# A change to a kernel

A Trainium2 kernel in raw Bass. Each change is traced through the code before it is run; then its result is given, and at the end why.

## The inputs

From the reference program:

~~~python
kernel_name = 'mk_decoder_preln_d2_seqx_r4_c517d3'
~~~

The reference program's inputs, by name, type and shape:

~~~text
x: float32 [16, 112, 256]
ctx_1024: float32 [16, 375, 256]
mask_Bx1x1xS2_bk0: bool [16, 1, 1, 375]
L0_attn_W_qkvf: float32 [1024, 256]
L0_attn_W_conv: float32 [16, 16, 4]
L0_attn_W_proj: float32 [256, 256]
L0_attn_W_ff1: float32 [256, 1024]
L0_attn_W_ff2: float32 [1024, 256]
L0_attn_ln1_g: float32 [256]
L0_attn_ln1_b: float32 [256]
L0_attn_ln2_g: float32 [256]
L0_attn_ln2_b: float32 [256]
L0_xattn_Wq: float32 [256, 256]
L0_xattn_bq: float32 [256]
L0_xattn_Wk: float32 [256, 256]
L0_xattn_bk: float32 [256]
L0_xattn_Wv: float32 [256, 256]
L0_xattn_bv: float32 [256]
L0_xattn_Wo: float32 [256, 256]
L0_xattn_bo: float32 [256]
L0_xattn_m_k: float32 [1, 64, 256]
L0_xattn_m_v: float32 [1, 64, 256]
L0_ffn_router_w: float32 [8, 256]
L0_ffn_w_fc: float32 [8, 1024, 256]
L0_ffn_w_proj: float32 [8, 256, 1024]
L0_ffn_shared_fc: float32 [1024, 256]
L0_ffn_shared_proj: float32 [256, 1024]
L1_attn_qkv_w: float32 [768, 256]
L1_attn_qkv_b: float32 [768]
L1_attn_out_w: float32 [256, 256]
L1_attn_out_b: float32 [256]
L1_attn_gate_w: float32 [256, 256]
L1_attn_gate_b: float32 [256]
L1_attn_pos_bias: float32 [40, 16]
L1_attn_scale_embed: float32 [40, 16]
L1_attn_if_gain: float32 [16]
L1_xattn_Wq: float32 [256, 256]
L1_xattn_bq: float32 [256]
L1_xattn_Wk: float32 [256, 256]
L1_xattn_bk: float32 [256]
L1_xattn_Wv: float32 [256, 256]
L1_xattn_bv: float32 [256]
L1_xattn_Wo: float32 [256, 256]
L1_xattn_bo: float32 [256]
L1_ffn_clip_x: float32 [1]
L1_ffn_clip_down: float32 [1]
L1_ffn_w_gate: float32 [704, 256]
L1_ffn_w_up: float32 [704, 256]
L1_ffn_w_down: float32 [256, 704]
~~~

## The kernel

This version passes the check below. Parts that the changes do not touch are left out, as marked.

~~~python
import math
from contextlib import ExitStack
import numpy as np
import concourse.bass as bass
from concourse import mybir
F32 = mybir.dt.float32
BF16 = mybir.dt.bfloat16
U8 = mybir.dt.uint8
U32 = mybir.dt.uint32
ALU = mybir.AluOpType
ACT = mybir.ActivationFunctionType
X = mybir.AxisListType.X
P = 128
NB, T, D = 16, 112, 256
C = D // P
TOK = NB * T
S2, MEM = 375, 64
H, HD = 16, 16
# ... lines 19 to 21 left out
FUT = 4
G = 448
GROUPS = TOK // G
DFF, E = 1024, 8
M8 = DFF // P
# ... lines 27 to 34 left out
    def __init__(self, const=0, regs=()):
        self.const, self.regs = const, tuple(regs)
# ... lines 37 to 51 left out
        self.sem, self.per = sem, per
    def start(self, eng):
        eng.sem_inc(self.sem, AHEAD * self.per)
    def after(self, step, k=0):
        return self.sem, step.times(self.per, AHEAD * self.per + k + 1)
# ... lines 57 to 61 left out
    def after(self, step):
        ways = len(self.sems)
        turn = At(step.const // ways, [(r, c // ways) for r, c in step.regs])
        return self.sem(step), turn.times(16 * self.per, 16 * self.per)
# ... lines 66 to 70 left out
        self.sem, self.n = sem, 0
    def inc(self, ins, by=1):
        ins.then_inc(self.sem, by)
        self.n += by
        return self.n
# ... lines 76 to 78 left out
    step(At(0), mid=False, end=False)
    step(At(1), end=False)
# ... lines 81 to 83 left out
    step(At(NB), now=False)
    step(At(NB + 1), now=False, mid=False)
class Scope:
    retired, cleared = [], []
    def __init__(self, nc, stage, reuse=False):
        self.nc, self.stage, self.reuse, self.stack, self.sems = nc, stage, reuse, ExitStack(), []
# ... lines 90 to 99 left out
    def clear_retired(pool):
        while Scope.retired:
            sem = Scope.retired.pop()
            pool.sem_clear(sem)
            Scope.cleared.append(sem)
    def semaphore(self, name):
        self.sems.append(self.nc.alloc_semaphore(f"{self.stage}_{name}"))
        return self.sems[-1]
    def sb(self, name, shape, dt=F32):
        return self.stack.enter_context(self.nc.sbuf_tensor(f"{self.stage}_{name}", shape, dt))
    def counter(self, name, per):
        return Signal(self.semaphore(name), per)
# ... lines 112 to 115 left out
    def block(self):
        return self.stack.enter_context(self.nc.Block())
AREAS = (3264, 4352)
class Weights:
# ... lines 120 to 132 left out
    def load(self, sp):
        for x, src in self.moves:
            self.loaded.inc(sp.dma_start(x, src), 16)
    def wait(self, eng):
        eng.wait_ge(self.loaded.sem, 16 * len(self.moves))
class NormSignals:
    def __init__(self, nc):
        self.summed, self.mean, self.centered, self.squared, self.paired, self.var, self.logvar, self.rstd, self.normed, self.affined = (
            nc.alloc_semaphore(f"norm_{name}")
            for name in ("summed", "mean", "centered", "squared", "paired", "var", "logvar", "rstd", "normed", "affined"))
        self.groups = self.affined_groups = 0
class Norm:
    def __init__(self, nc, ns, psum, averager, sq, src, dst, eps, gb=None):
        self.nc, self.ns, self.psum, self.averager, self.sq, self.src, self.dst, self.eps, self.gb = nc, ns, psum, averager, sq, src, dst, eps, gb
# ... lines 147 to 151 left out
    def ready(self, g):
        if self.gb is None:
            return self.ns.normed, self.done(g)
        return self.ns.affined, self.first_affined + g + 1
    def bank_read(self, g, half):
        return (self.ns.centered, self.ns.logvar)[half], self.done(g)
    def of(self, x, g):
        return x[:, :, g * G:(g + 1) * G]
    def sum_halves(self, eng, g, ops=None):
        eng.wait_ge(self.ns.normed, self.first)
        x = self.of(self.src, g)
        (ops or self.nc.gpsimd).tensor_tensor(self.sq[:, g, 0], x[:, 0], x[:, 1], ALU.add).then_inc(self.ns.summed, 1)
    def average(self, pe, g, bank):
        pe.wait_ge(self.ns.summed, self.done(g))
        self.nc.tensor.matmul(self.psum[:, bank, 0:G], self.averager[:], self.sq[:, g, 0], start=True, stop=True).then_inc(self.ns.mean, 1)
    def centre(self, dve, g, bank):
        dve.wait_ge(self.ns.mean, self.done(g))
        mean = self.psum[:, bank, 0:G].unsqueeze(1).broadcast_to([P, C, G])
        self.nc.vector.tensor_tensor(self.of(self.dst, g), self.of(self.src, g), mean, ALU.subtract).then_inc(self.ns.centered, 1)
    def square(self, act, g):
        act.wait_ge(self.ns.centered, self.done(g))
        self.nc.scalar.activation(self.sq[:, g], self.of(self.dst, g), ACT.Square).then_inc(self.ns.squared, 1)
    def sum_squares(self, eng, g, ops=None):
        eng.wait_ge(self.ns.squared, self.done(g))
        (ops or self.nc.gpsimd).tensor_tensor(self.sq[:, g, 0], self.sq[:, g, 0], self.sq[:, g, 1], ALU.add).then_inc(self.ns.paired, 1)
    def variance(self, pe, g, bank):
        pe.wait_ge(self.ns.paired, self.done(g))
        self.nc.tensor.matmul(self.psum[:, bank, 0:G], self.averager[:], self.sq[:, g, 0], start=True, stop=True).then_inc(self.ns.var, 1)
    def invert_root(self, act, g, bank):
        act.wait_ge(self.ns.var, self.done(g))
        self.nc.scalar.activation(self.sq[:, g, 1], self.psum[:, bank, 0:G], ACT.Ln, bias=self.eps[:, 0:1]).then_inc(self.ns.logvar, 1)
        act.wait_ge(self.ns.logvar, self.done(g))
        self.nc.scalar.activation(self.sq[:, g, 1], self.sq[:, g, 1], ACT.Exp, scale=-0.5).then_inc(self.ns.rstd, 1)
    def scale(self, dve, g):
# ... lines 186 to 196 left out
        self.before, self.behind = before, behind
# ... lines 198 to 200 left out
        g, half = (n - 7) // BATCHES_OF, (n - 7) % BATCHES_OF
# ... lines 202 to 208 left out
        for norm, g, half in self.halves(n):
            (norm.average, norm.variance)[half](pe, g, bank)
    def wait_bank(self, pe, n):
        for norm, g, half in self.halves(n):
            pe.wait_ge(*norm.bank_read(g, half))
    def dve_centre(self, dve, n, bank):
        for norm, g, half in self.halves(n):
# ... lines 216 to 218 left out
        for norm, g, half in self.halves(n):
# ... lines 220 to 222 left out
        for norm, g, half in self.halves(n):
# ... lines 224 to 226 left out
        for norm, g, half in self.halves(n):
# ... lines 228 to 230 left out
        for norm, g in self.sums(n):
            norm.sum_halves(pool, g)
    def dve_sum(self, dve, n):
        for norm, g in self.sums(n):
            norm.sum_halves(dve, g, norm.nc.vector)
    def dve_pair_now(self, dve, n):
        for norm, g, half in self.halves(n):
# ... lines 238 to 240 left out
        for norm, g, half in self.halves(n - 1):
# ... lines 242 to 244 left out
        for norm, g, half in self.halves(n):
            if half == 0:
                norm.sum_squares(pool, g)
class FirstNorms:
    def __init__(self, nc, psum, averager, sq, xT, yT, hT, eps, gb, folded):
        self.nc, self.psum, self.averager, self.sq, self.xT, self.yT, self.hT, self.eps, self.gb, self.f = nc, psum, averager, sq, xT, yT, hT, eps, gb, folded
# ... lines 251 to 257 left out
    def load(self, eng, xT_dram, g):
        self.loaded[g].inc(eng.dma_start(self.of(self.xT, g), xT_dram.rearrange("(c p) t -> p c t", p=P)[:, :, g * G:(g + 1) * G]), 16)
# ... lines 260 to 285 left out
    def dve(self, dve):
        nc, s, f = self.nc, self.sig, self.f
        def centre(g):
            dve.wait_ge(s["mean"], g + 1)
            mean = self.psum[:, g, 0:G].unsqueeze(1).broadcast_to([P, C, G])
            nc.vector.tensor_tensor(self.of(self.yT, g), self.of(self.xT, g), mean, ALU.subtract).then_inc(s["centered"], 1)
# ... lines 292 to 322 left out
    def act(self, act, affine_loaded):
        nc, s, f = self.nc, self.sig, self.f
        def square(g):
            act.wait_ge(s["centered"], g + 1)
            nc.scalar.activation(self.sq[:, g], self.of(self.yT, g), ACT.Square).then_inc(s["squared"], 1)
# ... lines 328 to 366 left out
class Folded:
    def __init__(self, nc, sb, psum, a, part):
        self.nc, self.psum, self.dram, self.part = nc, psum, a, part
# ... lines 370 to 372 left out
        self.full = sb("fold_full", [P, C, 2, FUT, D])
        self.loaded = Chain(nc.alloc_semaphore("fold_loaded"))
        self.made, self.read_even, self.read_odd = (nc.alloc_semaphore(f"fold_{x}") for x in ("made", "read_even", "read_odd"))
    def load(self, eng):
        a = self.dram
        self.loaded.inc(eng.dma_start(self.convT[:], a["a0_convT"]), 16)
        self.loaded.inc(eng.dma_start(self.wkv[:, :, 0], a["a0_wkm"].rearrange("(c p) n -> p c n", p=P)), 16)
        self.loaded.inc(eng.dma_start(self.wkv[:, :, 1], a["a0_wv"].rearrange("(c p) n -> p c n", p=P)), 16)
        self.loaded.inc(eng.dma_start(self.wfT[:], a["a0_wfT"].rearrange("(c p) n -> p c n", p=P)), 16)
    def bank(self, t):
        return self.psum[:, 4 + t % 4, :]
# ... lines 384 to 407 left out
    def copy_even(self, dve, turns):
        for t in turns:
# ... lines 410 to 495 stand in the diff
CHUNK_ROWS = [CHUNK, CHUNK, CHUNK, MEM]
def slot_of_head(h):
    return 4 * (2 * (h // 8) + h % 2) + h % 8 // 2
SCORE_BANKS = 6
BANK_USES = []
for _n in range(NB + 1):
    BANK_USES += [("maxima", _n - 1, 0)] if _n else []
    for _c in range(CHUNKS):
# ... lines 504 to 525 stand in the diff
        ctx_loaded = s.loads("ctx_loaded", 1, 3)
        q_made, q_read = s.counter("q_made", 2), s.counter("q_read", 2)
        k_made, k_read, k_read_odd = s.counter("k_made", 2), s.counter("k_read", 2), s.counter("k_read_odd", 2)
        v_made, v_read = s.counter("v_made", 2), s.counter("v_read", 2)
        scored, maxed, exped = s.counter("scored", 16), s.counter("maxed", 16), s.counter("exped", 16)
        maxima_turned, maxima_added = s.counter("maxima_turned", 1), s.counter("maxima_added", 1)
# ... lines 532 to 534 left out
        normed, projected, added = (s.counter(x, 1) for x in ("normed", "projected", "added"))
        filled, memory_ready = s.chain("filled"), s.chain("memory_ready")
        def ctx_load(sp, n):
            sp.dma_start(ctx[:, n % 3], ctxT[n].rearrange("(c p) s -> p c s", p=P)).then_inc(ctx_loaded.sem(At(n)), 16)
        def bank(*use):
            return USE_AT[use] % SCORE_BANKS
        def wait_bank_read(pe, *use):
            at = USE_AT[use] - SCORE_BANKS
            if at >= 0:
                kind, n, k = BANK_USES[at]
                pe.wait_ge(*{"scores": maxed, "tile": exped, "maxima": maxima_added}[kind].after(At(n), k))
# ... lines 546 to 553 stand in the diff
                ctx_load(sp, n)
        @block.tensor
        def _(pe):
            for x in (q_made, k_made, v_made, scored, maxima_turned, tile_made, mixed, projected):
                x.start(pe)
            def queries(g, m, bank):
                pe.wait_ge(*beside.before.ready(g))
                for c in range(C):
                    mm = nc.tensor.matmul(psum[:, bank, 0:G], wt["wq"][:, c, m * P:(m + 1) * P], hT[:, c, g * G:(g + 1) * G], start=c == 0, stop=c == C - 1)
                mm.then_inc(q_made.sem, 1)
            def keys(n, m, bank):
                if m == 0:
                    pe.wait_ge(*ctx_loaded.after(At(n)))
                for c in range(C):
                    mm = nc.tensor.matmul(psum[:, bank, 0:S2], wt["wk"][:, c, m * P:(m + 1) * P], ctx[:, n % 3, c], start=c == 0, stop=c == C - 1)
                mm.then_inc(k_made.sem, 1)
# ... lines 570 to 574 left out
            def scores(n, quad):
                m, e, t = quad // 2, quad % 2, n % BATCHES_OF * T
                if quad == 0:
                    pe.wait_ge(*k_read.after(At(n), 1))
                    pe.wait_ge(*k_read_odd.after(At(n), 1))
                    pe.wait_ge(*q_read.after(At(n // BATCHES_OF), 1))
                for r in range(4):
                    use = "scores", n, 4 * quad + r
                    wait_bank_read(pe, *use)
                    rows = slice(32 * r, 32 * r + 32)
                    nc.tensor.matmul(psum[0:T, bank(*use), 0:KEYS], qz[rows, n // BATCHES_OF % 2, e, m, t:t + T], kT[rows, n % 3, m, e], start=True, stop=True).then_inc(scored.sem, 1)
            def turn_maxima(n):
                pe.wait_ge(*maxed.after(At(n), 15))
                wait_bank_read(pe, "maxima", n, 0)
                for k in range(4):
                    mm = nc.tensor.transpose(psum[:, bank("maxima", n, 0), k * T:(k + 1) * T], negmax[:, n % 2, k], ident[0:T, 0:T])
                mm.then_inc(maxima_turned.sem, 1)
            def tiles(n, c):
# ... lines 593 to 595 left out
                for k in range(4):
                    m, e = k // 2, k % 2
                    for r in range(4):
                        use, rows = ("tile", n, 4 * c + r), slice(32 * r, 32 * r + 32)
                        if k == 0:
                            wait_bank_read(pe, *use)
# ... lines 602 to 604 left out
            def mix(n, c):
# ... lines 606 to 609 left out
                for p in range(2):
                    pe.wait_ge(*exped.after(At(n), 4 * c + 2 * p + 1))
                    for m in range(2):
                        g = 2 * m + p
                        for k in range(HG):
                            mm = nc.tensor.matmul(psum[32 * k:32 * k + 32, 7, g * T:(g + 1) * T], v[0:rows, n % 2, c, HG * g + k, :], probs[0:rows, 4 * (c % 2) + 2 * p + k // 2, 2 * m + k % 2], start=c + p + m == 0, stop=c + p + m == CHUNKS + 1)
                    mm.then_inc(mixed.sem, 1)
            def output_of_two(n):
                pe.wait_ge(*normed.after(At(n + 1)))
                for m in range(C):
# ... lines 620 to 630 stand in the diff
                group = n // BATCHES_OF
                for i in range(SLOTS_):
# ... lines 633 to 642 left out
                    if i == 3 and before:
                        pe.wait_ge(*v_read.after(At(min(n, NB) - 1), 1))
                        pe.wait_ge(*added.after(At((n - 4) // 2)))
# ... lines 646 to 664 left out
                    if i == 13 and n % BATCHES_OF in (1, 2) and group + 1 < GROUPS:
                        pe.wait_ge(*v_read.after(At(n), 1))
                        pe.wait_ge(*added.after(At((n - 3) // 2)))
                        queries(group + 1, n % BATCHES_OF - 1, 6)
                    if i == 14 and beside.halves(n):
                        pe.wait_ge(*v_read.after(At(min(n, NB - 1)), 1))
                        pe.wait_ge(*added.after(At((n - 3) // 2)))
                        if n % BATCHES_OF in (1, 2) and group + 1 < GROUPS:
                            pe.wait_ge(*q_read.after(At(group + 1), n % BATCHES_OF - 1))
                        beside.pe(pe, n, 6)
        @block.scalar
# ... lines 676 to 682 stand in the diff
                nc.scalar.activation(kT[:, n % 3, m, 0, 0:S2], psum[:, bank, 0:S2], ACT.Identity, bias=key_bias[:, m, 0:1], scale=const["half"][:, 2:3]).then_inc(k_read.sem, 1)
            def exps(n, c, some):
                rows = CHUNK_ROWS[c]
                for r in some:
# ... lines 687 to 689 left out
                    nc.scalar.activation(probs[0:rows, 4 * (c % 2) + r], psum[0:rows, bank("tile", n, 4 * c + r), 0:G].rearrange("p (k t) -> p k t", k=4), ACT.Exp, **mask).then_inc(exped.sem, 1)
            def invert(n):
                act.wait_ge(*spread.after(At(n)))
                nc.scalar.activation(rden[:], rden[:], ACT.Ln).then_inc(logged.sem, 1)
                act.wait_ge(*logged.after(At(n)))
# ... lines 695 to 702 stand in the diff
                    if i == 0 and last:
                        act.wait_ge(*mixed.after(At(n - 2), 7))
# ... lines 705 to 717 left out
        def _(dve):
            for x in (q_read, k_read_odd, v_read, maxed, maxima_added, spread, added):
                x.start(dve)
            def take_queries(g, m, bank):
                dve.wait_ge(*q_made.after(At(g), m))
                if g >= 2:
                    dve.wait_ge(*scored.after(At((g - 1) * BATCHES_OF - 1), 15))
                    dve.wait_ge(*maxima_added.after(At((g - 1) * BATCHES_OF - 1)))
                for e in range(2):
                    z = nc.vector.tensor_scalar(qz[:, g % 2, e, m], psum[:, bank, 0:G], wt["bq"][:, m:m + 1], const["half"][:, e:e + 1], ALU.add, ALU.mult)
                z.then_inc(q_read.sem, 1)
            def take_odd_keys(n, m, bank):
                dve.wait_ge(*k_read.after(At(n), m))
                dve.wait_ge(*tile_made.after(At(n - 3), 15))
                nc.vector.tensor_scalar(kT[:, n % 3, m, 1, 0:S2], psum[:, bank, 0:S2], const["half"][:, 3:4], key_bias[:, m, 1:2], ALU.mult, ALU.add).then_inc(k_read_odd.sem, 1)
            def take_values(n, part):
# ... lines 734 to 737 left out
                nc.vector.tensor_tensor(v[0:CHUNK, n % 2, some, :, 0:HD], psum[0:CHUNK, 6, 0:width * D].rearrange("p (c h d) -> p c h d", c=width, h=H),
                                        wt["bv"][0:CHUNK].rearrange("p (h d) -> p h d", h=H).unsqueeze(1).broadcast_to([CHUNK, width, H, HD]), ALU.add).then_inc(v_read.sem, 1)
            def mask_and_largest(n, slot):
# ... lines 741 to 743 left out
                nc.vector.tensor_tensor_reduce(unused[:, at], psum[0:T, at, 0:KEYS], masked[0:T, n * KEYS:(n + 1) * KEYS], -1.0, -3.0 * NEG, ALU.add, ALU.min,
                                               negmax[:, n % 2, slot // 4, 32 * r + HD * (1 - slot // 4 % 2):32 * r + HD * (1 - slot // 4 % 2) + 1]).then_inc(maxed.sem, 1)
            def add_maxima(n):
# ... lines 747 to 749 left out
                nc.vector.tensor_tensor(qmax[:].rearrange("p (m e) t -> p m e t", m=2), psum[:, bank("maxima", n, 0), 0:G].rearrange("p (m e t) -> p m e t", m=2, e=2),
                                        qz[:, n // BATCHES_OF % 2, :, :, t:t + T].rearrange("p e m t -> p m e t"), ALU.add).then_inc(maxima_added.sem, 1)
            def spread_denominators(n):
                dve.wait_ge(*mix_copied.after(At(n)))
                dve.wait_ge(*normed.after(At(n - 1)))
                nc.vector.stream_shuffle(rden[:], mixT[:, n % NM], [HD] * 32).then_inc(spread.sem, 1)
            def add_two(n):
                dve.wait_ge(*projected.after(At(n // 2)))
                for c in range(C):
# ... lines 759 to 781 stand in the diff
                for i in range(SLOTS_):
                    if i == 0 and before:
# ... lines 784 to 795 left out
                    if i == 13 and n % BATCHES_OF in (1, 2) and group + 1 < GROUPS:
                        take_queries(group + 1, n % BATCHES_OF - 1, 6)
                beside.dve_centre(dve, n, 6)
# ... lines 799 to 808 stand in the diff
                    pool.wait_ge(*mix_copied.after(At(n - 2)))
                    pool.wait_ge(*inverted.after(At(n - 2)))
                    x = mixT[:, (n - 2) % NM]
                    nc.gpsimd.tensor_tensor(x, x, rden[:], ALU.mult).then_inc(normed.sem, 1)
                beside.pool_pair(pool, n)
                if n and beside.sums(n):
                    pool.wait_ge(*added.after(At((n - 3) // 2)))
# ... lines 816 to 825 left out
def join_and_prepare(nc, psum, const, routes, shared, w, norm, hT, accT, qz_all, gateT, skewed, stored, next_weights, quant):
    wt = w.at
    got = routes.result
    up, down = shared.at["up"], shared.at["down"]
    LAST = GROUPS - 1
    last = slice(LAST * G, GROUPS * G)
    with Scope(nc, "join") as s:
        room = s.sb("rows", [P, ROW_WAYS * H * T])
        rows = room[0:T].rearrange("p (w h t) -> p w h t", w=ROW_WAYS, h=H)
        hidden = room[:, 0:M8 * G].rearrange("p (m t) -> p m t", m=M8)
        relu = room[:, M8 * G:(M8 + 2) * G].rearrange("p (m t) -> p m t", m=2)
        up_made, relu_made, hidden_made, down_made, shared_added = (s.semaphore(x) for x in ("up_made", "relu_made", "hidden_made", "down_made", "shared_added"))
        scaled, scaled_ahead, joined, turned, added = (s.semaphore(x) for x in ("scaled", "scaled_ahead", "joined", "turned", "added"))
        q_made, q_read, gate_made, gate_read = (s.semaphore(x) for x in ("q_made", "q_read", "gate_made", "gate_read"))
        product, even, odd = s.counter("product", NG), s.counter("even_copied", 2), s.counter("odd_copied", 2)
        block = s.block()
# ... lines 842 to 857 left out
        def _(sp):
            w.load(sp)
            sp.wait_ge(down_made, M8)
            next_weights.load(sp)
            for n in range(NB):
                sp.wait_ge(*even.after(At(n), 1))
                sp.wait_ge(*odd.after(At(n), 1))
                dst = bass.AP(skewed.tensor, n * H * T * T, [[T, T], [T * T, H], [1, T]])
                sp.dma_start(dst, rows[:, n % ROW_WAYS]).then_inc(stored.sem(At(n)), 16)
        @block.gpsimd
        def _(pool):
            def scale(b):
                pool.wait_ge(routes.fetched[b // FETCH].sem, 16 * 2 * FETCH)
                nc.gpsimd.tensor_scalar(got[0][:, b], got[0][:, b], routes.weight[0][:, b:b + 1], None, ALU.mult).then_inc(scaled_ahead, 1)
# ... lines 872 to 880 left out
        def _(pe):
# ... lines 882 to 900 left out
            def average(g):
                if g:
                    pe.wait_ge(*norm.bank_read(g - 1, 1))
                norm.average(pe, g, 7)
            def queries(g, m):
                if m == 0:
                    pe.wait_ge(*norm.ready(g))
                if g:
                    wait_bank_read(pe, "queries", (g, m))
                for c in range(C):
                    mm = nc.tensor.matmul(psum[:, bank_of("queries", (g, m)), 0:G], wt["wq"][:, c, m * P:(m + 1) * P], hT[:, c, g * G:(g + 1) * G], start=c == 0, stop=c == C - 1)
                mm.then_inc(q_made, 1)
# ... lines 913 to 959 left out
        def _(act):
# ... lines 961 to 996 left out
        def _(dve):
# ... lines 998 to 1010 left out
            def sum_halves(g):
                dve.wait_ge(added, BATCHES_OF * (g + 1))
                norm.sum_halves(dve, g, nc.vector)
            def take_queries(g, m):
                dve.wait_ge(q_made, 2 * g + m + 1)
                for e in range(2):
                    z = nc.vector.tensor_scalar(qz_all[:, e, m, g * G:(g + 1) * G], psum[:, bank_of("queries", (g, m)), 0:G], wt["bq"][:, m:m + 1], const["half"][:, e:e + 1], ALU.add, ALU.mult)
                z.then_inc(q_read, 1)
# ... lines 1019 to 1069 left out
class CrossOperands:
    def __init__(self, nc, room, w, ctxT):
        self.w, self.ctxT = w, ctxT
        self.ctx = room[:, 0].rearrange("p (u c b t) -> p u c b t", u=2, c=C, b=BATCHES_OF)
        self.kT = room[:, 1].rearrange("p (u m t) -> p u m t", u=2, m=2)
        self.qz = room[:, 2:4].rearrange("p e (u m t) -> p u e m t", u=2, m=2)
        self.ctx_loaded = Loads([nc.alloc_semaphore(f"cross_context_loaded_{k}") for k in range(2)], BATCHES_OF)
        self.q_made, self.q_read, self.k_made, self.k_read = (Signal(nc.alloc_semaphore(f"cross_{x}"), 2) for x in ("q_made", "q_read", "k_made", "k_read"))
    def load(self, sp, g):
        for b in range(BATCHES_OF):
            sp.dma_start(self.ctx[:, g % 2, :, b], self.ctxT[g * BATCHES_OF + b].rearrange("(c p) s -> p c s", p=P)[:, :, 0:T]).then_inc(self.ctx_loaded.sem(At(g)), 16)
def token_attention(nc, kind, stage, psum, const, w, hT, accT, beside, ready, next_weights, ctxT=None, qz_all=None, gateT=None, skewed=None, startup=None, folded=None, big=None, spare=None, room=None, stored=None, perceptron=None, ups_ahead=None, weights=None, cross=None):
# ... lines 1082 to 1084 left out
    with Scope(nc, stage, reuse=True) as s:
# ... lines 1086 to 1089 left out
        kT = cross.kT if causal else s.sb("kT", [P, 2, 2, G])
        v = room[0][:, 0:NV * H * 32].rearrange("p (u h d) -> p u h d", u=NV, h=H) if causal else s.sb("v", [P, NV, C, 2 * P] if future else [P, NV, H, 32])
        rowmax = s.sb("rowmax", [T, 2, H])
        probs = (big if future else room[1])[0:T, 0:2 * H * T].rearrange("p (u h s) -> p u h s", u=2, h=H)
        turned = spare[0:T, 0:4 * HG * T].rearrange("p (i k t) -> p i k t", i=4, k=HG) if not future else s.sb("turned", [T, 4, HG, T])
        NR = 1 if offset else 2
        rden = qz_all[:, 1, 0, 0:NR * G].rearrange("p (u t) -> p u t", u=NR) if causal else s.sb("rden", [T, 2, H] if future else [P, NR, G])
        wt = w.at
        if future:
            qz = s.sb("qz", [P, 2, 2, 2, G])
# ... lines 1100 to 1130 left out
        normed, projected, added = (s.counter(x, 1) for x in ("normed", "projected", "added"))
        filled = s.chain("filled")
# ... lines 1133 to 1139 left out
        block = s.block()
# ... lines 1141 to 1274 left out
                    mm = nc.tensor.matmul(psum[:, m, 0:G], perceptron.at["up"][:, c, m * P:(m + 1) * P], hT[:, c, 0:G], start=c == 0, stop=c == C - 1)
# ... lines 1276 to 1369 left out
            def take_keys(g, m, bank):
                act.wait_ge(*k_made.after(At(g), m))
                if g >= 2:
                    act.wait_ge(*scored.after(At((g - 1) * BATCHES_OF - 1), NG - 1))
                if future:
                    nc.scalar.copy(kT[:, g % 2, m], psum[:, bank, 0:G]).then_inc(k_read.sem, 1)
                else:
                    nc.scalar.activation(kT[:, g % 2, m], psum[:, bank, 0:G], ACT.Identity, bias=wt["bk"][:, m:m + 1]).then_inc(k_read.sem, 1)
# ... lines 1378 to 1389 left out
                nc.scalar.activation(cross.kT[:, 0, m], psum[:, bank, 0:G], ACT.Identity, bias=cross.w.at["bk"][:, m:m + 1]).then_inc(cross.k_read.sem, 1)
# ... lines 1391 to 1515 left out
                        z = nc.vector.tensor_scalar(qz[:, g % 2, e, m], psum[:, bank, 0:G], const["half"][:, e:e + 1], None, ALU.mult)
# ... lines 1517 to 1819 left out
    up, down = shared.at["up"], shared.at["down"]
    H4 = M8 // 2
    LAST = GROUPS - 1
    hidden = sq[:].rearrange("p g c t -> p (g c t)").rearrange("p (m t) -> p m t", m=M8)
# ... lines 1824 to 1827 left out
        e_up = s.sb("up", [P, AHEAD_BLOCKS, C, DFF])
        e_down = s.sb("down", [P, AHEAD_BLOCKS, M8, D])
# ... lines 1830 to 1842 left out
        before = plan[0:T, 0:T]
        earlier = plan[:, T:T + P]
# ... lines 1845 to 1865 left out
        up_ready = s.counter("up_ready", 2)
# ... lines 1867 to 1871 left out
        block = s.block()
# ... lines 1873 to 2168 left out
        self.largest_of, self.scale, self.inverse = (sb(f"weight_{x}", [P, 2 * NT_ + C]) for x in ("largest", "scale", "inverse"))
# ... lines 2170 to 2191 left out
    for x, largest, _, _ in weight_pieces(quant, raw):
        quant.largest.inc(nc.vector.tensor_reduce(largest, x, X, ALU.max, apply_absolute_value=True))
# ... lines 2194 to 2200 left out
    x, _, inverse, rounded = weight_pieces(quant, raw)[i // 3]
# ... lines 2202 to 2213 left out
        self.nc, self.psum, self.identb, self.rounded = nc, psum, identb, quant.rounded
        self.up = [room[:, k * C * INTER:(k + 1) * C * INTER].rearrange("p (c n) -> p c n", c=C) for k in range(2)]
        self.down = room[:, 2 * C * INTER:2 * C * INTER + NT_ * D].rearrange("p (m n) -> p m n", m=NT_)
        self.made, self.taken = nc.alloc_semaphore("weights_turned"), nc.alloc_semaphore("turned_weights_taken")
    def bank(self, k):
        return self.psum[:, TURN_BANKS[k], :].bitcast(BF16)
# ... lines 2220 to 2244 left out
PAIRS = NT_ // 2
PAIR_ROWS = [P, P, REST]
POOL_TILES, DVE_TILES = (1, 3), (0, 2, 4, 5)
def quantised(nc, psum, const, quant, weights, hT, accT, tail, out):
# ... lines 2249 to 2251 left out
    LAST = GROUPS - 1
    with Scope(nc, "quant") as s:
# ... lines 2254 to 2263 left out
        both = s.sb("both", [P, 2 * NT_])
# ... lines 2265 to 2270 left out
        joined, up_taken, pool_joined = s.counter("joined", NT_ - len(POOL_TILES)), s.counter("up_taken", len(POOL_TILES)), s.counter("pool_joined", len(POOL_TILES))
        h_scaled, h_clipped = (s.counter(x, PAIRS) for x in ("h_scaled", "h_clipped"))
        h_rounded, h_rounded_last = s.counter("h_rounded", PAIRS - 1), s.counter("h_rounded_last", 1)
        down_used, added = s.counter("down_used", PAIRS), s.counter("added", 1)
        stored = s.chain("stored")
        block = s.block()
# ... lines 2277 to 2292 left out
        def _(sp):
            for g in range(GROUPS):
                sp.wait_ge(*added.after(At(g)))
                stored.inc(sp.dma_start(out.rearrange("(c p) t -> p c t", p=P)[:, :, tokens(g)], accT[:, :, tokens(g)]), 16)
            sp.wait_ge(stored.sem, stored.n)
# ... lines 2298 to 2336 left out
        def _(act):
# ... lines 2338 to 2386 left out
        def _(dve):
# ... lines 2388 to 2483 left out
        def _(pool):
# ... lines 2485 to 2498 left out
def decoder(nc, a, out):
    with ExitStack() as stack:
        def sb(name, shape, dt=F32):
            return stack.enter_context(nc.sbuf_tensor(name, shape, dt))
        psum = stack.enter_context(nc.psum_tensor("psum", [P, 8, 512], F32))
        xT = sb("xT", [P, C, TOK])
        hT = sb("hT", [P, C, TOK])
# ... lines 2506 to 2509 left out
        half = sb("half", [P, 6])
# ... lines 2511 to 2522 left out
        const = {"ident": ident, "maskf": maskf[:], "spreader": spreader, "identb": identb, "maskb": maskb, "masked": masked, "key_mask": key_mask, "round": rnd, "one": one, "half": half, "rank": rank, "plan": a["plan"]}
# ... lines 2524 to 2542 left out
        f0 = Weights(nc, "f0", areas[1], up_down("a0_ff1", "a0_ff2"))
        x0 = Weights(nc, "x0", areas[0], {"wq": fm("x0_wq", D), "bq": flat("x0_bq", P, C), "wk": fm("x0_wk", D), "bk": flat("x0_bk", P, C),
                                         "wv": fm("x0_wv", D), "bv": row("x0_bv"), "wo": wide("x0_wo"), "bo": flat("x0_bo", P, C),
                                         "m_k": (a["x0_mk"].rearrange("(c p) n -> p c n", p=P), (P, C, MEM)), "m_v": flat("x0_mv", MEM, H, HD)})
        shared = Weights(nc, "shared", areas[1], up_down("shared_up", "shared_down"))
# ... lines 2548 to 2555 left out
        with nc.sbuf_tensor("yT", [P, C, TOK], F32) as yT, ExitStack() as fold_stack:
            def sb_f(name, shape, dt=F32):
                return fold_stack.enter_context(nc.sbuf_tensor(name, shape, dt))
            big = sb_f("fold_part", [P, C * FUT * 2 * D])
            folded = Folded(nc, sb_f, psum, a, big[:].rearrange("p (c f d) -> p c f d", c=C, f=FUT))
# ... lines 2561 to 2595 left out
            ups_ahead = nc.alloc_semaphore("perceptron_ups_ahead")
            n2 = norm(yT, hT, ln2)
            n3 = norm(xT, hT)
            n4 = norm(xT, hT)
# ... lines 2600 to 2604 left out
            def load_flags(sp):
                flags_loaded.inc(sp.dma_start(flags[:], a["mask"].broadcast_to([P, NB * S2 // 4])), 16)
                flags_loaded.inc(sp.dma_start(key_flags[:], a["key_mask"]), 16)
            def mask_keys(dve, g):
                some = slice(g * BATCHES_OF, (g + 1) * BATCHES_OF)
                keys = masked[:].rearrange("p (b s) -> p b s", b=NB)[:, some]
                dve.wait_ge(flags_loaded.sem, 32)
                if g == 0:
                    nc.vector.tensor_scalar(key_mask[0:CHUNK], key_flags[:].bitcast(U8), NEG, None, ALU.mult)
# ... lines 2614 to 2621 stand in the diff
            with nc.sbuf_tensor("raw_weights", [P, 3, NT_ * D], F32) as raw:
                mixture(nc, psum, const, routes, a["router_w"], shared, a["moe_up"], a["moe_down"], hT, xT, sq, masked[:].bitcast(F32), n4, zeroed, quant, raw,
                        lambda sp: load_to_quantise(nc, sp, quant, raw, {x: a["q_" + x] for x in ("gate", "up", "down", "clip_x", "clip_down")}))
            qz_all = held.enter_context(nc.sbuf_tensor("qz_all", [P, 2, C, TOK], F32))
# ... lines 2626 to 2651 left out
def laid_out(i):
# ... lines 2653 to 2693 left out
    bq, bk, bv = np.split(i["L1_attn_qkv_b"], 3)
# ... lines 2695 to 2720 left out
~~~

## The check

Each version is built for the chip and then run in the instruction-level simulator with its race detector on. The run must end, and the outputs must be finite and agree with the reference within bounds. A version can fail by a data race, a semaphore race, a deadlock, NaN or inf, wrong values, a read of memory that it has not written, or a refusal by the build. The simulator fills memory that was never written with NaN and refuses most reads of bytes that still belong to an earlier tile. The race detector takes semaphore waits and drains, with what follows from them, as order. Queue order serves between TensorE's matmuls and transposes, except in the row-tile case below; on another engine it does not order a compute instruction's write after an earlier compute instruction's read, whatever the distance. It also counts as data races, when nothing orders them, two engines on one PSUM bank and 32-partition quadrant, reads included; two matmuls from different row tiles of one tiling mode into one bank and quadrant; and two Pool instructions in which different Q7 cores both read or both write the same 16 partitions, the cores being counted from each operand's start partition. A wait on an engine's compute instruction covers its earlier compute instructions. Most reads of SBUF or PSUM bytes last written under another tensor's name are refused, padding included.

## Change 1, to the kernel above

~~~diff
--- before.py
+++ after.py
@@ -410,86 +410,96 @@
             dve.wait_ge(self.made, t + 1)
             self.nc.vector.tensor_copy(*self.place(t)).then_inc(self.read_even, 1)
 UPS_AHEAD = 4
-def gelu_perceptron(nc, psum, w, hT, accT, yT, beside, next_weights, load_flags, mask_keys, ups_ahead):
+def gelu_perceptron(nc, s, psum, w, hT, accT, yT, beside, next_weights, load_flags, mask_keys, ups_ahead):
     up, down = w.at["up"], w.at["down"]
-    with Scope(nc, "f0", reuse=True) as s:
-        hidden = s.sb("hidden", [P, M8, G])
-        up_ready, act_done, hidden_read = s.counter("up_ready", M8), s.counter("act_done", M8), s.counter("hidden_read", M8)
-        joined, added = s.counter("joined", 1), s.counter("added", 1)
-        block = s.block()
-        @block.sync
-        def _(sp):
-            load_flags(sp)
-            next_weights.load(sp)
-        @block.tensor
-        def _(pe):
-            for x in (up_ready, hidden_read):
-                x.start(pe)
-            pe.sem_inc(up_ready.sem, UPS_AHEAD)
-            w.wait(pe)
-            for g in range(GROUPS):
-                n, t = At(g), slice(g * G, (g + 1) * G)
-                pe.wait_ge(*beside.before.ready(g))
-                for m in range(UPS_AHEAD if g == 0 else 0, M8):
-                    pe.wait_ge(*act_done.after(n if m >= 4 else n - 1, (m - 4) % M8))
-                    for c in range(C):
-                        mm = nc.tensor.matmul(psum[:, m % 4, 0:G], up[:, c, m * P:(m + 1) * P], hT[:, c, t], start=c == 0, stop=c == C - 1)
-                    mm.then_inc(up_ready.sem, 1)
-                norm, other = (beside.before, GROUPS - 1) if g == 0 else (beside.behind, g - 1)
-                if g:
-                    pe.wait_ge(*(beside.before if g == 1 else beside.behind).bank_read(GROUPS - 1 if g == 1 else g - 2, 0))
-                norm.average(pe, other, 6)
-                pe.wait_ge(*added.after(n - 1))
-                for k in range(M8):
-                    pe.wait_ge(*act_done.after(n, k))
-                    for m in range(C):
-                        mm = nc.tensor.matmul(psum[:, 4 + m, 0:G], down[:, k, m * P:(m + 1) * P], hidden[:, k], start=k == 0, stop=k == M8 - 1)
-                    mm.then_inc(hidden_read.sem, 1)
-                    if k == 5:
-                        norm.variance(pe, other, 7)
-        @block.scalar
-        def _(act):
-            act_done.start(act)
-            for g in range(GROUPS):
-                n = At(g)
-                if g:
-                    nc.scalar.preload_act_table(ACT.Gelu)
-                for m in range(M8):
-                    if g == 0 and m < UPS_AHEAD:
-                        act.wait_ge(ups_ahead, m + 1)
-                    else:
-                        act.wait_ge(*up_ready.after(n, m))
-                    act.wait_ge(*hidden_read.after(n - 1, m))
-                    nc.scalar.activation(hidden[:, m], psum[:, m % 4, 0:G], ACT.Gelu).then_inc(act_done.sem, 1)
-                norm, other = (beside.before, GROUPS - 1) if g == 0 else (beside.behind, g - 1)
-                norm.square(act, other)
-                nc.scalar.preload_act_table_set("natural_log_exp_and_others")
-                norm.invert_root(act, other, 7)
-        @block.vector
-        def _(dve):
-            added.start(dve)
-            for g in range(GROUPS):
-                n, t = At(g), slice(g * G, (g + 1) * G)
-                norm, other = (beside.before, GROUPS - 1) if g == 0 else (beside.behind, g - 1)
-                norm.centre(dve, other, 6)
-                norm.scale(dve, other)
+    LAST = GROUPS - 1
+    hidden = s.sb("hidden", [P, M8, G])
+    up_ready, act_done, hidden_read = s.counter("up_ready", M8), s.counter("act_done", M8), s.counter("hidden_read", M8)
+    joined, added = s.counter("joined", 1), s.counter("added", 1)
+    def perceptron_sp(sp, first_contexts):
+        load_flags(sp)
+        next_weights.load(sp)
+        first_contexts()
+        sp.wait_ge(*hidden_read.after(At(LAST), M8 - 1))
+    def perceptron_pe(pe, first_operands):
+        for x in (up_ready, hidden_read):
+            x.start(pe)
+        pe.sem_inc(up_ready.sem, UPS_AHEAD)
+        w.wait(pe)
+        for g in range(GROUPS):
+            n, t = At(g), slice(g * G, (g + 1) * G)
+            pe.wait_ge(*beside.before.ready(g))
+            for m in range(UPS_AHEAD if g == 0 else 0, M8):
+                pe.wait_ge(*act_done.after(n if m >= 4 else n - 1, (m - 4) % M8))
+                for c in range(C):
+                    mm = nc.tensor.matmul(psum[:, m % 4, 0:G], up[:, c, m * P:(m + 1) * P], hT[:, c, t], start=c == 0, stop=c == C - 1)
+                mm.then_inc(up_ready.sem, 1)
+            norm, other = (beside.before, GROUPS - 1) if g == 0 else (beside.behind, g - 1)
+            if g:
+                pe.wait_ge(*(beside.before if g == 1 else beside.behind).bank_read(GROUPS - 1 if g == 1 else g - 2, 0))
+            norm.average(pe, other, 6)
+            pe.wait_ge(*added.after(n - 1))
+            for k in range(M8):
+                pe.wait_ge(*act_done.after(n, k))
+                for m in range(C):
+                    mm = nc.tensor.matmul(psum[:, 4 + m, 0:G], down[:, k, m * P:(m + 1) * P], hidden[:, k], start=k == 0, stop=k == M8 - 1)
+                mm.then_inc(hidden_read.sem, 1)
+                if k == 5:
+                    norm.variance(pe, other, 7)
+                    if g == LAST:
+                        pe.wait_ge(*act_done.after(n, M8 - 1))
+                        first_operands()
+    def perceptron_act(act):
+        act_done.start(act)
+        for g in range(GROUPS):
+            n = At(g)
+            if g:
+                nc.scalar.preload_act_table(ACT.Gelu)
+            for m in range(M8):
+                if g == 0 and m < UPS_AHEAD:
+                    act.wait_ge(ups_ahead, m + 1)
+                else:
+                    act.wait_ge(*up_ready.after(n, m))
+                act.wait_ge(*hidden_read.after(n - 1, m))
+                nc.scalar.activation(hidden[:, m], psum[:, m % 4, 0:G], ACT.Gelu).then_inc(act_done.sem, 1)
+            norm, other = (beside.before, GROUPS - 1) if g == 0 else (beside.behind, g - 1)
+            norm.square(act, other)
+            nc.scalar.preload_act_table_set("natural_log_exp_and_others")
+            norm.invert_root(act, other, 7)
+    def perceptron_dve(dve, prepare_memory, take_first):
+        added.start(dve)
+        for g in range(GROUPS):
+            n, t = At(g), slice(g * G, (g + 1) * G)
+            norm, other = (beside.before, GROUPS - 1) if g == 0 else (beside.behind, g - 1)
+            if g == LAST:
                 mask_keys(dve, g)
-                dve.wait_ge(*hidden_read.after(n, M8 - 1))
+                prepare_memory()
+            norm.centre(dve, other, 6)
+            norm.scale(dve, other)
+            if g < LAST:
+                mask_keys(dve, g)
+            else:
                 dve.wait_ge(*joined.after(n))
-                nc.vector.tensor_tensor(accT[:, :, t], accT[:, :, t], psum[:, 4:4 + C, 0:G], ALU.add).then_inc(added.sem, 1)
-        @block.gpsimd
-        def _(pool):
-            joined.start(pool)
-            Scope.clear_retired(pool)
-            beside.before.sum_halves(pool, GROUPS - 1)
-            beside.before.sum_squares(pool, GROUPS - 1)
-            for g in range(GROUPS):
-                t = slice(g * G, (g + 1) * G)
-                nc.gpsimd.tensor_tensor(accT[:, :, t], accT[:, :, t], yT[:, :, t], ALU.add).then_inc(joined.sem, 1)
-                if g:
-                    pool.wait_ge(*added.after(At(g - 1)))
-                    beside.behind.sum_halves(pool, g - 1)
-                    beside.behind.sum_squares(pool, g - 1)
+                take_first()
+            dve.wait_ge(*hidden_read.after(n, M8 - 1))
+            dve.wait_ge(*joined.after(n))
+            nc.vector.tensor_tensor(accT[:, :, t], accT[:, :, t], psum[:, 4:4 + C, 0:G], ALU.add).then_inc(added.sem, 1)
+    def perceptron_pool(pool, fill):
+        joined.start(pool)
+        Scope.clear_retired(pool)
+        beside.before.sum_halves(pool, GROUPS - 1)
+        beside.before.sum_squares(pool, GROUPS - 1)
+        for g in range(GROUPS):
+            t = slice(g * G, (g + 1) * G)
+            nc.gpsimd.tensor_tensor(accT[:, :, t], accT[:, :, t], yT[:, :, t], ALU.add).then_inc(joined.sem, 1)
+            if g:
+                pool.wait_ge(*added.after(At(g - 1)))
+                beside.behind.sum_halves(pool, g - 1)
+                beside.behind.sum_squares(pool, g - 1)
+            if g == 1:
+                fill()
+        pool.wait_ge(*added.after(At(LAST)))
+    return {"sp": perceptron_sp, "pe": perceptron_pe, "act": perceptron_act, "dve": perceptron_dve, "pool": perceptron_pool, "hidden": hidden}
 CHUNK = 125
 CHUNKS = 4
 KEYS = S2 + MEM
@@ -504,22 +514,23 @@
         BANK_USES += [("scores", _n, 4 * _c + _r) for _r in range(4)] if _n < NB else []
         BANK_USES += [("tile", _n - 1, 4 * _c + _r) for _r in range(4)] if _n else []
 USE_AT = {use: at for at, use in enumerate(BANK_USES)}
-def memory_attention(nc, psum, const, w, hT, accT, ctxT, beside, next_weights):
+def memory_attention(nc, psum, const, w, hT, accT, ctxT, beside, next_weights, front, yT, fold_part, fold_full):
     ident = const["ident"]
     SLOTS_ = 16
     with Scope(nc, "x0", reuse=True) as s:
         ctx = s.sb("ctx", [P, 3, C, S2])
-        qz = s.sb("qz", [P, 2, 2, 2, G])
         kT = s.sb("kT", [P, 3, 2, 2, KEYS])
-        v = s.sb("v", [P, 2, CHUNKS, H, 32])
         negmax = s.sb("negmax", [T, 2, 4, P])
-        unused = s.sb("unused", [T, SCORE_BANKS, KEYS])
-        qmax = s.sb("qmax", [P, 4, T])
-        key_bias = s.sb("key_bias", [P, 2, 2])
-        probs = s.sb("probs", [P, 8, 4, T])
         NM = 4
         mixT = s.sb("mixT", [P, NM, G])
-        rden = s.sb("rden", [P, G])
+        qz = yT[:].rearrange("p c t -> p (c t)").rearrange("p (u e m t) -> p u e m t", u=2, e=2, m=2)
+        probs = front["hidden"][:].rearrange("p m t -> p (m t)").rearrange("p (u k t) -> p u k t", u=8, k=4)
+        v = fold_full[:].rearrange("p c x f d -> p (c x f d)").rearrange("p (u c h d) -> p u c h d", u=2, c=CHUNKS, h=H)
+        ends = [SCORE_BANKS * KEYS, SCORE_BANKS * KEYS + G, SCORE_BANKS * KEYS + G + 4 * T, SCORE_BANKS * KEYS + G + 4 * T + 4]
+        unused = fold_part[0:T, 0:ends[0]].rearrange("p (b s) -> p b s", b=SCORE_BANKS)
+        rden = fold_part[:, ends[0]:ends[1]]
+        qmax = fold_part[:, ends[1]:ends[2]].rearrange("p (k t) -> p k t", k=4)
+        key_bias = fold_part[:, ends[2]:ends[3]].rearrange("p (m e) -> p m e", m=2)
         masked, key_mask = const["masked"], const["key_mask"]
         wt = w.at
         mk, mv = wt["m_k"], wt["m_v"]
@@ -546,8 +557,10 @@
         block = s.block()
         @block.sync
         def _(sp):
-            for n in range(3):
-                ctx_load(sp, n)
+            def first_contexts():
+                for n in range(3):
+                    ctx_load(sp, n)
+            front["sp"](sp, first_contexts)
             next_weights.load(sp)
             for n in range(3, NB):
                 sp.wait_ge(*v_made.after(At(n - 3), 1))
@@ -620,11 +633,13 @@
                     for g in range(NG):
                         mm = nc.tensor.matmul(psum[:, 6, 2 * m * T:2 * (m + 1) * T], wt["wo"][:, g, m * P:(m + 1) * P], mixT[:, n % NM:n % NM + 2, g * T:(g + 1) * T], start=g == 0, stop=g == NG - 1)
                 mm.then_inc(projected.sem, 1)
-            w.wait(pe)
-            queries(0, 0, 4)
-            queries(0, 1, 5)
-            keys(0, 0, 6)
-            keys(0, 1, 7)
+            def first_operands():
+                w.wait(pe)
+                queries(0, 0, 0)
+                queries(0, 1, 1)
+                keys(0, 0, 2)
+                keys(0, 1, 3)
+            front["pe"](pe, first_operands)
             pe.wait_ge(memory_ready.sem, 13)
             for n in range(NB + 2):
                 now, before, last = n < NB, 1 <= n <= NB, n >= 2
@@ -676,7 +691,7 @@
         def _(act):
             for x in (k_read, exped, mix_copied, logged, inverted):
                 x.start(act)
-            nc.scalar.preload_act_table_set("natural_log_exp_and_others")
+            front["act"](act)
             def take_keys(n, m, bank):
                 act.wait_ge(*k_made.after(At(n), m))
                 act.wait_ge(*tile_made.after(At(n - 3), 15))
@@ -695,8 +710,8 @@
                 nc.scalar.activation(rden[:], rden[:], ACT.Exp, scale=-1.0).then_inc(inverted.sem, 1)
             w.wait(act)
             act.wait_ge(memory_ready.sem, 4)
-            take_keys(0, 0, 6)
-            take_keys(0, 1, 7)
+            take_keys(0, 0, 2)
+            take_keys(0, 1, 3)
             for n in range(NB + 2):
                 now, before, last = n < NB, 1 <= n <= NB, n >= 2
                 for i in range(SLOTS_):
@@ -759,23 +774,26 @@
                     x = accT[:, c, n * T:(n + 2) * T]
                     a = nc.vector.scalar_tensor_tensor(x, psum[:, 6, 2 * c * T:2 * (c + 1) * T], wt["bo"][:, c:c + 1], x, ALU.add, ALU.add)
                 a.then_inc(added.sem, 1)
-            w.wait(dve)
-            take_queries(0, 0, 4)
-            take_queries(0, 1, 5)
-            for m in range(2):
-                for e in range(2):
-                    memory_ready.inc(nc.vector.tensor_scalar(key_bias[:, m, e:e + 1], wt["bk"][:, m:m + 1], const["half"][:, 2 + e:3 + e], const["half"][:, 4 + e:5 + e], ALU.mult, ALU.add))
-            dve.wait_ge(filled.sem, 2)
-            memory_ready.inc(nc.vector.tensor_scalar(mk, mk, HD ** 0.5, None, ALU.mult))
-            dve.wait_ge(memory_ready.sem, 5)
-            for u in range(3):
-                for e in range(2):
-                    memory_ready.inc(nc.vector.tensor_scalar(kT[:, u, :, e, S2:KEYS], mk, const["half"][:, 2 + e:3 + e], const["half"][:, 4 + e:5 + e], ALU.mult, ALU.add))
-            for u in range(2):
-                memory_ready.inc(nc.vector.tensor_scalar(v[0:MEM, u, 3, :, 0:HD], mv, MEM ** 0.5, None, ALU.mult))
-            dve.wait_ge(memory_ready.sem, 4)
-            take_odd_keys(0, 0, 6)
-            take_odd_keys(0, 1, 7)
+            def prepare_memory():
+                w.wait(dve)
+                for m in range(2):
+                    for e in range(2):
+                        memory_ready.inc(nc.vector.tensor_scalar(key_bias[:, m, e:e + 1], wt["bk"][:, m:m + 1], const["half"][:, 2 + e:3 + e], const["half"][:, 4 + e:5 + e], ALU.mult, ALU.add))
+                dve.wait_ge(filled.sem, 2)
+                memory_ready.inc(nc.vector.tensor_scalar(mk, mk, HD ** 0.5, None, ALU.mult))
+                dve.wait_ge(memory_ready.sem, 5)
+                for u in range(3):
+                    for e in range(2):
+                        memory_ready.inc(nc.vector.tensor_scalar(kT[:, u, :, e, S2:KEYS], mk, const["half"][:, 2 + e:3 + e], const["half"][:, 4 + e:5 + e], ALU.mult, ALU.add))
+                for u in range(2):
+                    memory_ready.inc(nc.vector.tensor_scalar(v[0:MEM, u, 3, :, 0:HD], mv, MEM ** 0.5, None, ALU.mult))
+            def take_first():
+                take_queries(0, 0, 0)
+                take_queries(0, 1, 1)
+                dve.wait_ge(memory_ready.sem, 4)
+                take_odd_keys(0, 0, 2)
+                take_odd_keys(0, 1, 3)
+            front["dve"](dve, prepare_memory, take_first)
             for n in range(NB + 2):
                 now, before, last = n < NB, 1 <= n <= NB, n >= 2
                 group = n // BATCHES_OF
@@ -799,10 +817,11 @@
                 beside.dve_scale(dve, n)
         @block.gpsimd
         def _(pool):
+            def fill():
+                filled.inc(nc.gpsimd.memset(negmax[:], 0.0))
+                filled.inc(nc.gpsimd.memset(v[:], 1.0))
             normed.start(pool)
-            Scope.clear_retired(pool)
-            filled.inc(nc.gpsimd.memset(negmax[:], 0.0))
-            filled.inc(nc.gpsimd.memset(v[:], 1.0))
+            front["pool"](pool, fill)
             beside.pool_sum(pool, 0)
             for n in range(NB + 2):
                 if n >= 2:
@@ -2614,8 +2633,9 @@
                 dve.wait_ge(zeroed.sem, zeroed.n)
                 nc.vector.memset(keys[:, :, S2:KEYS], 0.0)
                 nc.vector.tensor_scalar(keys[:, :, 0:S2], flags[:].bitcast(U8).rearrange("p (b s) -> p b s", b=NB)[:, some], NEG, None, ALU.mult)
-            gelu_perceptron(nc, psum, f0, hT, xT, yT, Beside(n2, n3), x0, load_flags, mask_keys, ups_ahead)
-        memory_attention(nc, psum, const, x0, hT, xT, a["ctxT"], Beside(n3, n4), shared)
+            with Scope(nc, "f0", reuse=True) as perceptron_scope:
+                front = gelu_perceptron(nc, perceptron_scope, psum, f0, hT, xT, yT, Beside(n2, n3), x0, load_flags, mask_keys, ups_ahead)
+                memory_attention(nc, psum, const, x0, hT, xT, a["ctxT"], Beside(n3, n4), shared, front, yT, big, folded.full)
         quant = QuantisedWeights(nc, sb)
         with ExitStack() as held:
             routes = Routes(nc, lambda name, shape, dt=F32: held.enter_context(nc.sbuf_tensor(name, shape, dt)), slots_x, slots_y)
~~~

### Trace

**Step 1. Hunks in order.**
- Hunk 1: `gelu_perceptron` takes an outer scope `s`, has no block, and returns closures. `first_operands` runs after `k == 5` of the last group. `prepare_memory` and `take_first` run in the last DVE group, and `fill` runs in Pool group 1. SP ends with a wait on `hidden_read`; Pool ends with a wait on `added`.
- Hunk 2: `qz` lies over `yT`, `probs` over `hidden`, `v` over `fold_full`, and `unused`, `rden`, `qmax`, `key_bias` over `fold_part`.
- Hunk 3: SP calls `front["sp"]`, then loads `shared`.
- Hunk 4: the first queries and keys move from PSUM banks 4 to 7 to banks 0 to 3.
- Hunks 5 and 6: ACT runs its front, then `take_keys` on banks 2 and 3.
- Hunk 7: the DVE preparation is split into two closures.
- Hunk 8: Pool's fills become a closure, and one `clear_retired` goes.
- Hunk 9: the call moves inside the `yT` scope; since `gelu_perceptron` has no block now (hunk 1), the block end between the two stages disappears.

**Step 2. Do the new views fit?** `qz` needs 2·2·2·448 = 3584 columns, and `yT` has 2·1792 = 3584. `probs` needs 8·4·112 = 3584, and `hidden` has 8·448 = 3584. `v` needs 2·4·16·32 = 4096, and `fold_full` has 2·2·4·256 = 4096. In `fold_part` the ends are 6·439 = 2634, 3082, 3530 and 3534, under 4096. The four pieces are disjoint. Each view keeps one tensor name for its writes and reads. The shapes agree.

**Step 3. Does `qz` overwrite `yT` too soon?** The first half of `qz` is columns 0 to 1791, which is all tokens of `yT[:, 0]`. Pool reads `yT` in four joins and in `beside.before.sum_halves(pool, GROUPS - 1)`. DVE runs `dve.wait_ge(*joined.after(n))` with n = 3 before `take_first()`. That increment is on Pool's last join, and a wait covers Pool's earlier instructions. DVE's own read in `centre` at g = 0 is followed by `centered`, ACT's square, and the later `rstd` and `up_ready` chains that come back to DVE. The `joined` wait closes the question.

**Step 4. `v`, `negmax`, `kT`, `key_bias`.** Pool fills `v` at g = 1, and DVE waits `filled.sem, 2` before writing `v[0:MEM, u, 3]`. `memory_ready` counts 4 (`key_bias`), 5 (`mk`), 11 (`kT`) and 13 (`v`), which matches the PE wait for 13. `take_keys` waits for 4. `key_mask` and `masked` were formerly published by the block end. PE now waits for `k_read_odd` in `scores`, which follows all `mask_keys` writes on DVE, and ACT's exponentials follow PE's tiles. These are ordered.

**Step 5. Weights and contexts.** SP issues the flags, the `x0` weights and three contexts without waiting. It then waits `hidden_read.after(At(LAST), M8 - 1)` before `shared` goes into `areas[1]`, where `f0` lives. The last increment is on the k = 7 matmul, after every read of `up` and `down`. No early overwrite.

**Step 6. Can the front deadlock?** In group 3, PE issues the up products and `average(2)`, then k = 0 to 5, then `variance(2)`, then `first_operands`. That needs the `x0` weights and context 0, both already issued, and n3's group 0, normed at g = 1. DVE needs Pool's third join and `rstd` for `scale`, then `q_made`. ACT reaches `take_keys` after `invert_root`, needing `var` and `memory_ready` 4. DVE's `take_odd_keys` then needs `k_read`. PE's k = 6 and 7 need nothing from DVE. The front drains with no cycle.

**Step 7. Banks 0 to 3.** Before the queries and keys, `pe.wait_ge(*act_done.after(n, M8 - 1))` covers all GELU reads of banks 0 to 3. In the main loop `scores(0, 0)` waits for `k_read`, `k_read_odd` and `q_read` at index 1, so every reader of banks 0 to 3 has finished before those banks are rewritten.

**Step 8. Who protects banks 4 and 5?** The last group's sums are in `psum[:, 4 + m, 0:G]`. DVE reads them in `nc.vector.tensor_tensor(accT[:, :, t], accT[:, :, t], psum[:, 4:4 + C, 0:G], ALU.add)`. That instruction comes after `take_first()` in DVE's queue.

`BANK_USES` for `_n = 0` begins with scores 0 to 15, so uses 0 to 5 take banks 0 to 5. Scores 4 and 5 of quad 1 are in banks 4 and 5. In `wait_bank_read`, `at = USE_AT[use] - SCORE_BANKS` is -2 for score 4 and -1 for score 5, so `if at >= 0` skips the wait. Quad 1 also has no entry wait, because `if quad == 0` holds those.

Quad 0's latest DVE wait is `k_read_odd.after(At(0), 1)`, the last instruction of `take_first()`. The add stands behind it, and DVE must still wait for `hidden_read` of k = 7. PE does not wait for the last `added`: its loop uses `added.after(n - 1)`, so group 3 waits only for group 2. The `added` inside the memory loop is a different counter, and at n = 0 its printed uses need only earlier steps.

Pool waits for `added.after(At(LAST))`, but that order belongs to Pool, and no printed PE line before quad 1 waits for Pool. Formerly the block end ordered this pair, and banks 4 and 5 then held the queries, covered by `q_read`.

**Step 9. Could a left-out slot supply the order?** Lines 633 to 642 and 646 to 664 are not printed. A wait there on a later DVE instruction, such as `v_read` of batch 0, would order the add if it came before quad 1. The printed bank 6 wait at i = 3 names `v_read` of the batch before, which suggests the current batch's bank 6 work comes after slot 3. At n = 0 that branch is off. The printed lines supply no order.

**Step 10. Banks 6 and 7.** DVE's `centre(2)` read bank 6 before `take_first`, and ACT's `invert_root` read bank 7 before `take_keys`. Quad 0's waits cover both. Only banks 4 and 5 remain open.

**Step 11. Space and semaphores.** `ctx`, `kT`, `negmax` and `mixT` add 9000 + 21072 + 4096 + 7168 bytes to what is live in `f0`. The total cannot be formed, since many allocations are left out. `Scope`'s release code is not printed either.

**Step 12. Weighing.** The forecast is a data race on PSUM banks 4 and 5. PE's scores 4 and 5 of batch 0 write them with no printed wait for DVE's last add. The Trainium skill's PSUM page says two engines on one bank and quadrant must be kept apart by semaphore. The race detector goes by order, so timing would not hide the pair. A hidden slot wait or a space refusal are the remaining doubts.

Verdict before the run: it fails with a data race (chance of passing: 17 in 100).

### Result

The version failed with a data race.

~~~text
PsumBankConflict: PSUM bank conflict (core 0): DVE READ(psum) and the earlier PE WRITE(psum) both use PSUM bank 4, partitions 0-31, and nothing orders them: the earlier instruction is PE instruction #1229 and engine DVE is only synchronized with PE instructions through #1222.
Prior Instruction I-4036 :  PE Matmult out=[dt.float32@psum_set+2048:[[4096, 112], [1, 439]]] in=[dt.float32@x0_kT_set+439:[[5268, 32], [1, 439]], dt.float32@yT_set+896:[[3584, 32], [1, 112]]] start_tensor_calc=True stop_tensor_calc=True tile_size=(32, 128) tile_position=(0, 0)  update:S[x0_scored]++1
Current Instruction I-8821 : DVE TensorTensor wait:S[f0_joined]>=8 out=[dt.float32@xT_set+1344:[[3584, 128], [1792, 2], [1, 448]]] in=[dt.float32@xT_set+1344:[[3584, 128], [1792, 2], [1, 448]], dt.float32@psum_set+2048:[[4096, 128], [512, 2], [1, 448]]] op=AluOpType.add  update:S[f0_added]++1
~~~

## Trying a fix

Step 8 found it. I-4036 is score 4 of batch 0: `psum_set+2048` is bank 4, `x0_kT_set+439` and `yT_set+896` its quad 1 operands. I-8821 is the last group's add, `xT_set+1344`. PE must wait for that `added` before quad 1; the end of `perceptron_pe` covers banks 4 and 5 together.

~~~diff
--- before.py
+++ after.py
@@ -450,4 +450,5 @@
                         pe.wait_ge(*act_done.after(n, M8 - 1))
                         first_operands()
+        pe.wait_ge(*added.after(At(LAST)))
     def perceptron_act(act):
         act_done.start(act)
~~~

The wait puts DVE's last add before every score of PE's main loop, so both banks are read before they are rewritten. It closes no cycle: PE has already issued k = 6 and 7 and the first operands, and the add needs only those, Pool's last join and ACT's `take_keys`. The count is the one Pool already waits for. What remains is a second fault hidden behind the first, perhaps in left-out slots or the new views. Chance of passing: 85 in 100.

The patched version passed the check.

The run confirms that the new wait orders the last add before batch 0's scores; the patched version was not run on a chip. The patch cures the fault but also holds quad 0, so quad 0's overlap with that add is given up. The forecast's "the add needs only those, Pool's last join and ACT's `take_keys`" is false: DVE's queue ahead of it also waits on the norm's `mean` and `rstd`, the weights and `filled`.

## Why change 1 failed

The deciding rule, in the message and in the Trainium skill's PSUM page, is that two engines on one bank and quadrant need order. Before the change the perceptron's own block ended before attention began, and banks 4 and 5 then held the queries, covered by `q_read`. A chip can give wrong results too: that page says collisions give wrong data, and a `start=True` score can overwrite sums not yet added.

The trace in hindsight. The forecast was right, and step 8 decided it. Two side statements are false. Step 6 says "DVE needs Pool's third join"; `joined.after(n)` with n = 3 is the fourth, since `after` asks for n + 1 increments above the `AHEAD` start. Step 8 says "no printed PE line before quad 1 waits for Pool"; `average` and `variance` wait on `summed` and `paired`, which Pool signals, though none lies behind Pool's last `added` wait. Neither changes the finding. Step 9 rested on left-out slots and a guess about bank 6; the message settles that no hidden wait orders the pair. Step 11's space doubt is settled too, since the version was built and ran. The patched version passed, so no second fault stood behind this one in the check.

To carry over. When two stages are merged and the block end between them goes, list each PSUM bank the first stage still reads or writes at its end, and find the wait or drain that orders that use before another engine's first read or write there in the second stage, especially where a rotation skips its wait on first use.
